# Start-up and first-window schedule of a hand-synchronised attention + MoE kernel: separate context loads, interleaved first groups, weight-split low halves in pieces, two-part fills, per-head row waits

A Trainium2 kernel in raw Bass, reviewed for correctness before it was run.

## The reference

~~~python
import numpy as np
import jax
import jax.numpy as jnp
def _softmax(x, axis=-1):
    return jax.nn.softmax(x, axis=axis)
def _gelu(x):
    return jax.nn.gelu(x, approximate=True)
def _silu(x):
    return jax.nn.silu(x)
def _sigmoid(x):
    return jax.nn.sigmoid(x)
def _layernorm(x, axis=-1, eps=1e-05):
    m = jnp.mean(x, axis=axis, keepdims=True)
    v = jnp.var(x, axis=axis, keepdims=True)
    return (x - m) / jnp.sqrt(v + eps)
def _scatter_add(tgt, idx, src, axis=0):
    return tgt.at[idx].add(src)
def _segment_sum(src, seg, n):
    return jax.ops.segment_sum(src, seg, n)
kernel_name = 'mk_pixart_resid_d1_seqx_r4_c5c29e'
def setup_inputs(seed: int=0):
    np.random.seed(seed)
    _w = jnp.asarray
    def _rec_inputs():
        import jax
        import jax.numpy as jnp
        _rk = jax.random.key(seed)
        x = -0.0002928 + 1 * jax.random.normal(jax.random.fold_in(_rk, 1), (8, 256, 512), jnp.float32)
        _lenS = 256 - jax.random.randint(jax.random.fold_in(_rk, 7), (8,), 0, max(1, 256 // 4) + 1, jnp.int32)
        _lenS2 = 256 - jax.random.randint(jax.random.fold_in(_rk, 8), (8,), 0, max(1, 256 // 4) + 1, jnp.int32)
        _ctx_2048P = jax.random.normal(jax.random.fold_in(_rk, 11), (8, 16, 512), jnp.float32)
        _ctx_2048c = jax.random.dirichlet(jax.random.fold_in(_rk, 511), 0.3 * jnp.ones((16,), jnp.float32), (8, 256))
        _ctx_2048t = jnp.einsum('bsk,bkd->bsd', _ctx_2048c, _ctx_2048P)
        _ctx_2048t = _ctx_2048t * jax.lax.rsqrt(jnp.mean(jnp.square(_ctx_2048t)) + 1e-12) * 0.953939
        ctx_2048 = -1.39393e-06 + 0.999914 * (_ctx_2048t + 0.3 * jax.random.normal(jax.random.fold_in(_rk, 611), (8, 256, 512), jnp.float32))
        itok_B_779_1933 = jax.random.randint(jax.random.fold_in(_rk, 12), (8,), 779, 1934, jnp.int32)
        return (x, ctx_2048, itok_B_779_1933)
    x, ctx_2048, itok_B_779_1933 = _rec_inputs()
    def _L0_xcond_setup():
        import jax, jax.numpy as jnp
        import numpy as np
        NUM_HEADS = 8
        HEAD_DIM = 64
        AVG_K_LENGTH = 20
        SCALE = 1.0 / (HEAD_DIM ** 0.5 * float(np.log(AVG_K_LENGTH)))
        key = jax.random.key(seed)
        k1, k2, k3, k4 = jax.random.split(key, 4)
        B, HD, LQ, LK = (4, NUM_HEADS * HEAD_DIM, 512, 512)
        q = jax.random.normal(k1, (B, HD, LQ), dtype=jnp.float32)
        k = jax.random.normal(k2, (B, HD, LK), dtype=jnp.float32)
        v = jax.random.normal(k3, (B, HD, LK), dtype=jnp.float32)
        k_length = jax.random.randint(k4, (B,), 128, LK + 1, dtype=jnp.int32)
        return {'q': q, 'k': k, 'v': v, 'k_length': k_length}
    _L0_xcond_all = _L0_xcond_setup()
    _L0_xcond_in = {k: v for k, v in _L0_xcond_all.items() if k in ()}
    del _L0_xcond_all
    def _L0_ffn_setup():
        import jax, jax.numpy as jnp
        import numpy as np
        from jax import lax
        DIM = 512
        E = 8
        K = 2
        RANK = 32
        CAP_FACTOR = 1.25
        def gelu(x):
            return jax.nn.gelu(x, approximate=False)
        def _moe_forward(x, gate_w, w1, b1, w2, b2, wd, wu, sw1, sb1, sw2, sb2, swd, swu):
            B, S, D = x.shape
            T = B * S
            cap = max(1, int(T * CAP_FACTOR / E))
            xt = x.reshape(T, D)
            logits = xt @ gate_w
            probs_full = jax.nn.softmax(logits, axis=-1)
            top_p, top_i = lax.top_k(probs_full, K)
            out = jnp.zeros_like(xt)
            for k in range(K):
                e = top_i[:, k]
                w = top_p[:, k]
                onehot = jax.nn.one_hot(e, E, dtype=jnp.int32)
                pos_all = jnp.cumsum(onehot, axis=0) - 1
                pos = jnp.take_along_axis(pos_all, e[:, None], axis=1)[:, 0]
                keep = pos < cap
                pos_c = jnp.where(keep, pos, cap)
                buf = jnp.zeros((E, cap, D), x.dtype).at[e, pos_c].set(xt * keep[:, None].astype(x.dtype), mode='drop')
                h = gelu(jnp.einsum('ecd,edf->ecf', buf, w1) + b1[:, None, :])
                y = jnp.einsum('ecf,efd->ecd', h, w2) + b2[:, None, :]
                a = jnp.einsum('ecr,erd->ecd', gelu(jnp.einsum('ecd,edr->ecr', buf, wd)), wu)
                y = y + a
                tok = y[e, jnp.minimum(pos_c, cap - 1)]
                out = out + tok * keep[:, None].astype(x.dtype) * w[:, None]
            sh = gelu(xt @ sw1 + sb1) @ sw2 + sb2
            sh = sh + gelu(xt @ swd) @ swu
            out = out + 0.2 * sh
            return out.reshape(B, S, D)
        key = jax.random.key(seed)
        ks = jax.random.split(key, 16)
        s = 0.02
        d, h = (DIM, 4 * DIM)
        inp = {'x': jax.random.normal(ks[0], (4, 512, d), dtype=jnp.float32), 'gate_w': jax.random.normal(ks[1], (d, E), dtype=jnp.float32) * s, 'w1': jax.random.normal(ks[2], (E, d, h), dtype=jnp.float32) * s, 'b1': jnp.zeros((E, h), dtype=jnp.float32), 'w2': jax.random.normal(ks[3], (E, h, d), dtype=jnp.float32) * s, 'b2': jnp.zeros((E, d), dtype=jnp.float32), 'wd': jax.random.normal(ks[4], (E, d, RANK), dtype=jnp.float32) * s, 'wu': jax.random.normal(ks[5], (E, RANK, d), dtype=jnp.float32) * s, 'sw1': jax.random.normal(ks[6], (d, h), dtype=jnp.float32) * s, 'sb1': jnp.zeros((h,), dtype=jnp.float32), 'sw2': jax.random.normal(ks[7], (h, d), dtype=jnp.float32) * s, 'sb2': jnp.zeros((d,), dtype=jnp.float32), 'swd': jax.random.normal(ks[8], (d, RANK), dtype=jnp.float32) * s, 'swu': jax.random.normal(ks[9], (RANK, d), dtype=jnp.float32) * s}
        return inp
    _L0_ffn_all = _L0_ffn_setup()
    _L0_ffn_in = {k: v for k, v in _L0_ffn_all.items() if k in ('gate_w', 'w1', 'b1', 'w2', 'b2', 'wd', 'wu', 'sw1', 'sb1', 'sw2', 'sb2', 'swd', 'swu')}
    del _L0_ffn_all
    return {'x': x, 'ctx_2048': ctx_2048, 'itok_B_779_1933': itok_B_779_1933, 'L0_ffn_gate_w': _L0_ffn_in['gate_w'], 'L0_ffn_w1': _L0_ffn_in['w1'], 'L0_ffn_b1': _L0_ffn_in['b1'], 'L0_ffn_w2': _L0_ffn_in['w2'], 'L0_ffn_b2': _L0_ffn_in['b2'], 'L0_ffn_wd': _L0_ffn_in['wd'], 'L0_ffn_wu': _L0_ffn_in['wu'], 'L0_ffn_sw1': _L0_ffn_in['sw1'], 'L0_ffn_sb1': _L0_ffn_in['sb1'], 'L0_ffn_sw2': _L0_ffn_in['sw2'], 'L0_ffn_sb2': _L0_ffn_in['sb2'], 'L0_ffn_swd': _L0_ffn_in['swd'], 'L0_ffn_swu': _L0_ffn_in['swu']}
def reference(x, ctx_2048, itok_B_779_1933, L0_ffn_gate_w, L0_ffn_w1, L0_ffn_b1, L0_ffn_w2, L0_ffn_b2, L0_ffn_wd, L0_ffn_wu, L0_ffn_sw1, L0_ffn_sb1, L0_ffn_sw2, L0_ffn_sb2, L0_ffn_swd, L0_ffn_swu):
    import jax
    import jax.numpy as jnp
    def _L0_xcond_ref(q, k, v, k_length):
        import jax, jax.numpy as jnp
        import numpy as np
        NUM_HEADS = 8
        HEAD_DIM = 64
        AVG_K_LENGTH = 20
        SCALE = 1.0 / (HEAD_DIM ** 0.5 * float(np.log(AVG_K_LENGTH)))
        b, hd, lq = q.shape
        lk = k.shape[-1]
        d = hd // NUM_HEADS
        qh = q.reshape(b, NUM_HEADS, d, lq)
        kh = k.reshape(b, NUM_HEADS, d, lk)
        vh = v.reshape(b, NUM_HEADS, d, lk)
        s = SCALE * jnp.log(k_length.astype(jnp.float32))[:, None, None, None]
        attn = jnp.einsum('bhdq,bhdk->bhqk', qh, kh)
        attn = jax.nn.softmax(s * attn, axis=-1)
        out = jnp.einsum('bhqk,bhdk->bhdq', attn, vh)
        return out.reshape(b, hd, lq)
    def _L0_ffn_ref(x, gate_w, w1, b1, w2, b2, wd, wu, sw1, sb1, sw2, sb2, swd, swu):
        import jax, jax.numpy as jnp
        import numpy as np
        from jax import lax
        DIM = 512
        E = 8
        K = 2
        RANK = 32
        CAP_FACTOR = 1.25
        def gelu(x):
            return jax.nn.gelu(x, approximate=False)
        def _moe_forward(x, gate_w, w1, b1, w2, b2, wd, wu, sw1, sb1, sw2, sb2, swd, swu):
            B, S, D = x.shape
            T = B * S
            cap = max(1, int(T * CAP_FACTOR / E))
            xt = x.reshape(T, D)
            logits = xt @ gate_w
            probs_full = jax.nn.softmax(logits, axis=-1)
            top_p, top_i = lax.top_k(probs_full, K)
            out = jnp.zeros_like(xt)
            for k in range(K):
                e = top_i[:, k]
                w = top_p[:, k]
                onehot = jax.nn.one_hot(e, E, dtype=jnp.int32)
                pos_all = jnp.cumsum(onehot, axis=0) - 1
                pos = jnp.take_along_axis(pos_all, e[:, None], axis=1)[:, 0]
                keep = pos < cap
                pos_c = jnp.where(keep, pos, cap)
                buf = jnp.zeros((E, cap, D), x.dtype).at[e, pos_c].set(xt * keep[:, None].astype(x.dtype), mode='drop')
                h = gelu(jnp.einsum('ecd,edf->ecf', buf, w1) + b1[:, None, :])
                y = jnp.einsum('ecf,efd->ecd', h, w2) + b2[:, None, :]
                a = jnp.einsum('ecr,erd->ecd', gelu(jnp.einsum('ecd,edr->ecr', buf, wd)), wu)
                y = y + a
                tok = y[e, jnp.minimum(pos_c, cap - 1)]
                out = out + tok * keep[:, None].astype(x.dtype) * w[:, None]
            sh = gelu(xt @ sw1 + sb1) @ sw2 + sb2
            sh = sh + gelu(xt @ swd) @ swu
            out = out + 0.2 * sh
            return out.reshape(B, S, D)
        return _moe_forward(x, gate_w, w1, b1, w2, b2, wd, wu, sw1, sb1, sw2, sb2, swd, swu)
    x = x + _L0_xcond_ref(_layernorm(x, axis=-1), ctx_2048, ctx_2048, itok_B_779_1933)
    x = x + _L0_ffn_ref(_layernorm(x, axis=-1), L0_ffn_gate_w, L0_ffn_w1, L0_ffn_b1, L0_ffn_w2, L0_ffn_b2, L0_ffn_wd, L0_ffn_wu, L0_ffn_sw1, L0_ffn_sb1, L0_ffn_sw2, L0_ffn_sb2, L0_ffn_swd, L0_ffn_swu)
    return x
_drawn_inputs = setup_inputs
def setup_inputs(seed=0):
    import zlib
    import numpy as np
    out = dict(_drawn_inputs(seed))
    spreads = {'L0_ffn_b1': (0.0, 0.734),
     'L0_ffn_b2': (0.0, 0.387),
     'L0_ffn_sb1': (0.0, 0.8),
     'L0_ffn_sb2': (0.0, 0.545)}
    factors = {'L0_ffn_wd': 8.0, 'L0_ffn_wu': 8.0, 'L0_ffn_swd': 8.0, 'L0_ffn_swu': 8.0}
    for name, (base, spread) in spreads.items():
        noise = np.random.default_rng([zlib.crc32(name.encode()), seed]).standard_normal(out[name].shape)
        drawn = base * np.exp(spread * noise) if base else spread * noise
        out[name] = jnp.asarray(drawn.astype(out[name].dtype))
    for name, factor in factors.items():
        out[name] = (out[name] * factor).astype(out[name].dtype)
    return out
~~~

## The kernel before

This version passed the check below.

Parts that the change does not touch are left out, as marked.

~~~python
from contextlib import ExitStack
import concourse.bass as bass
from concourse import mybir
import numpy as np
F32 = mybir.dt.float32
BF16 = mybir.dt.bfloat16
I32 = mybir.dt.int32
ALU = mybir.AluOpType
ACT = mybir.ActivationFunctionType
X_AXIS = mybir.AxisListType.X
P = 128
B, C, L = 8, 256, 512
T, D = B * C, L
HEADS, HD = 8, 32
GROUPS = T // P
GH = P // HD
QT = L // P
UNITS = GH * QT
SCALE = 1.0 / (64 ** 0.5 * float(np.log(20)))
EPS = 1e-5
E, TOPK, RANK = 8, 2, 32
F = 4 * D
CAP = int(T * 1.25 / E)
SLOTS = TOPK * CAP
CH = SLOTS // P
KB, FB = D // P, F // P
PASS = 256
GPP = PASS // P
PASSES = GROUPS // GPP
DROPPED = 1 << 14
STACK = 6
WIDE = RANK * 3
NX, NS = 4, 4
NPH = 8
NST = 3
WINDOWS = GROUPS // 2
EARLY = 8
EARLY_GROUPS = GROUPS - 4
HP = P // TOPK
def over(stream):
    return next(stream, "over") == "over"
def work_order():
    plan = []
    def add(*unit):
        plan.append(unit)
    def prepare(g):
        for name, gaps in (("stats", 1), ("aggr", 1), ("rstd", 4), ("norm", 1), ("x_hi", 1), ("x_lo", 1), ("c_lo", 1), ("bounce", 1)):
            add(name, g)
# ... lines 49 to 81 left out
    def max_rows(g):
        add("rows", g)
        for h in range(GH):
            yield
            add("row", g, h)
    def scores(first, last):
        for n in range(first, last):
            add("score", n // UNITS, n % UNITS)
# ... lines 90 to 101 left out
    def route(part):
# ... lines 103 to 107 left out
        for k in range(10):
            add("slot", part, k)
            yield
    def scatter(first, last):
        for g in range(first, last):
            for k in range(TOPK):
                add("scatter", g, k)
                yield
    def one_of(streams, n=1):
        for _ in range(n):
            while streams and over(streams[0]):
                streams.pop(0)
    def open_window(w):
# ... lines 121 to 129 left out
        n = 0
        while chain:
            n += 1
            one_of(chain, 2)
            one_of(downs, 2 if n < 8 else 1)
            if n > 1:
                one_of(earlier)
            if n < 5:
                next(score, None)
            one_of(placed)
        if w < WINDOWS:
            add("turn_v", 2 * w + 1)
            add("load", 2 * w + 2) if 2 * w + 2 < GROUPS else None
        one_of(earlier, 9)
        last, rows = [tokens(b)], [rows2(b)]
        while last:
            one_of(last)
            one_of(rows)
            one_of(downs, 2)
        one_of(rows, 3)
        one_of(downs, 99)
        for _ in score:
            pass
        if w < WINDOWS:
            add("parts", 2 * w)
            if 2 * w + 3 < GROUPS:
                add("load", 2 * w + 3)
    def scores_and_up(w):
        a = 2 * w
        score = scores((a + 1) * UNITS, (a + 2) * UNITS)
        rows = max_rows(a)
        for n, _ in enumerate(shared_up(w - 1)):
            if n >= 3:
                next(rows, None)
            next(score, None)
        for _ in score:
            pass
        add("parts", a + 1)
    def exponentials_and_down(w):
        downs = [shared_down(w - 1, 0)] if w else []
        for k, g in enumerate((2 * w, 2 * w + 1)):
            score = iter(())
            if k == 1:
                side = [average(g - 1), norm2(g - 1), rows2(g - 1)]
            elif w < WINDOWS - 1:
                side = [prepare(n) for n in (g + 2, g + 3)]
                if w == 0:
                    score = scores(UNITS, 2 * UNITS)
            else:
                side = []
            values = []
            rows = max_rows(g + 1)
            for i in range(UNITS):
                add("exp", g, i)
                next(score, None)
                if k == 0 and w and i >= 4:
                    next(rows, None)
                if w == 0 and k * UNITS + i in (2, 14, 18, 22, 26):
                    add("w_split", 3 + (2, 14, 18, 22, 26).index(k * UNITS + i))
                if i >= 4 * k:
                    one_of(side, 3 if k and i < 6 else 2)
                if w == WINDOWS - 1:
                    if early:
                        one_of(early, 4)
                    else:
                        one_of(placed)
                if k == 1 and i >= UNITS - EARLY and g + 1 < GROUPS:
                    add("score", g + 1, i - (UNITS - EARLY))
                if i % 2:
                    one_of(downs)
                if i % GH == 1 and (i > GH or k == 1):
                    values = [value_step(g * QT + i // GH - 1)]
                if i % GH in (1, 3):
                    one_of(values)
            if k == 0 and w == 0:
                add("parts", 1)
                for _ in rows:
                    pass
            while side:
                one_of(side)
        one_of(downs, 99)
    def beside(*streams):
        streams = list(streams)
        while streams:
            streams = [s for s in streams if not over(s)]
            yield
    add("load", 0)
    add("load", 1)
    add("small")
    add("w_load", 0)
    for _ in prepare(0):
        pass
    add("w_load", 1)
    for _ in prepare(1):
        pass
    add("fills")
    for k in range(2, 8):
        add("w_load", k)
    add("rank_load")
    add("w_split", 0)
    for i, _ in enumerate(scores(0, UNITS)):
        if i in (0, 4):
            add("turn_v", i // 4)
        if i in (6, 12):
            add("load", 1 + i // 6)
        if i in (2, 8):
            add("w_split", 1 + i // 8)
    add("scales")
    add("parts", 0)
    for _ in max_rows(0):
        pass
    early, placed = [], []
    exponentials_and_down(0)
    add("wd", E)
    for w in range(1, WINDOWS):
        open_window(w)
        if w == 1:
            add("b2_parts")
            add("wu", E)
        scores_and_up(w)
        if w == WINDOWS - 1:
            add("start_routing")
            early, placed = [route(0)], [scatter(0, EARLY_GROUPS)]
        exponentials_and_down(w)
    open_window(WINDOWS)
    one_of(placed, 99)
    routing = [route(1)]
    for _ in shared_up(7):
        one_of(routing, 3)
    one_of(routing, 99)
    for _ in scatter(EARLY_GROUPS, GROUPS):
        pass
# ... lines 262 to 309 left out
def build(nc, x, ctx_in, itok, gate_w, w1, b1, w2, b2, wd, wu, sw1, sb1, sw2, sb2, swd, swu, out):
    stack = ExitStack()
    with stack:
        def sb(name, shape, dt):
            return stack.enter_context(nc.sbuf_tensor(name, shape, dt))
        def sem(name):
            return stack.enter_context(nc.semaphore(name))
# ... lines 317 to 320 left out
        parts_dram = nc.dram_tensor("split_parts", [2, 4, P, L], BF16, kind="Internal").ap()
        xn_rows = nc.dram_tensor("normed_rows", [T + P, 2 * D], BF16, kind="Internal").ap()
        table = nc.dram_tensor("slot_table", [E * SLOTS, 2], I32, kind="Internal").ap()
# ... lines 324 to 368 left out
        QS = [at(f"QS{i}", [P, GH, L], BF16, 2) for i in range(NS)]
        KS = [at(f"KS{i}", [P, GH, L], BF16, 2) for i in range(NS)]
        VT = [at(f"VT{i}", [P, L], F32, 4) for i in range(2)]
# ... lines 372 to 378 left out
        MS = at("MS", [P, UNITS, HD], BF16, 2)
# ... lines 380 to 414 left out
        PB = stack.enter_context(nc.psum_tensor("banks", [P, 8, 512], F32))
# ... lines 416 to 454 left out
        CONSTANTS, FILLS = 9, NS + 3
# ... lines 456 to 496 left out
            return 8 + j + 1
        def sync_program(sp):
            dma = nc.sync.dma_start
            for unit in plan:
                kind = unit[0]
                if kind == "load":
                    g = unit[1]
                    rows = slice(P * g, P * g + P)
                    if g >= NX:
                        sp.wait_ge(s_x2, g - NX + 1)
                        sp.wait_ge(s_x1st[g % NX], 16 * (g // NX))
                    dma(xin[g % NX][:, :], x_rows[rows, :]).then_inc(s_x[g % NX], 16)
                    if g >= 2:
                        sp.wait_ge(s_clo, g - 1)
                        sp.wait_ge(s_khi, g - 1)
                        sp.wait_ge(s_vt, g - 1)
                    dma(cin[g % 2][:, :], ctx_rows[rows, :]).then_inc(s_c[g % 2], 16)
                elif kind == "small":
                    dma(scale_i[:, :], itok.rearrange("(a b) -> a b", a=1).partition_broadcast(P).rearrange("p a b -> p (a b)")).then_inc(s_small, 16)
                    dma(gate[:, :, :], gate_w.rearrange("(k p) e -> p k e", p=P)).then_inc(s_small, 16)
                    dma(b1rows[:, :], b1.rearrange("e (c p) -> (e c) p", p=P)).then_inc(s_small, 16)
                    dma(sb1rows[:, :], sb1.rearrange("(c p) -> c p", p=P)).then_inc(s_small, 16)
                    dma(b2f[0:E, :], b2).then_inc(s_small, 16)
                    dma(b2f[E:E + 1, :], sb2.rearrange("(a d) -> a d", a=1)).then_inc(s_small, 16)
                elif kind == "bounce":
                    g = unit[1]
                    s = g % NS
                    if g >= NS:
                        sp.wait_ge(s_st, UNITS * (g - NS + 1))
                    sp.wait_ge(s_xlo, g + 1)
                    sp.wait_ge(s_clo, g + 1)
                    sp.wait_ge(s_khi, g + 1)
                    if g >= 2:
                        sp.wait_ge(s_stack[(g - 2) % NS], 16 * STACK * ((g - 2) // NS + 1))
                    dma(parts_dram[g % 2].rearrange("a p c -> p a c"), split[g % 2][:, :, :]).then_inc(s_parts, 16)
                    sp.wait_ge(s_parts, 16 * (g + 1))
                    for dst, parts in ((QS[s], (0, 1, 0)), (KS[s], (2, 2, 3))):
                        if g == 0 and dst is KS[0]:
                            continue
                        for k, which in enumerate(parts):
                            dma(dst[HD * k:HD * k + HD, :, :],
                                parts_dram[g % 2, which].rearrange("(h p) c -> p h c", p=HD)).then_inc(s_stack[s], 16)
                elif kind == "w_load":
                    n = unit[1]
                    w, q = (sw1, n) if n < 4 else (sw2, n - 4)
                    src = (w.rearrange("(k p) f -> p k f", p=P)[:, :, q * 512:q * 512 + 512] if n < 4
                           else w.rearrange("(k p) d -> p k d", p=P)[:, q * 4:q * 4 + 4, :])
                    dma(hstage[n].rearrange("p (a w) -> p a w", w=512), src).then_inc(s_hstage[n], 16)
                elif kind == "rank_load":
                    dma(wdf[:, :, :], swd.rearrange("(k p) r -> p k r", p=P)).then_inc(s_wd, 16)
                    for j in range(3):
                        dma(wuf[j * RANK:(j + 1) * RANK, :], swu).then_inc(s_wu, 16)
                elif kind == "wd" and unit[1] < E:
                    e = unit[1]
                    sp.wait_ge(s_wdc, nth[unit] - 1)
                    dma(wdf[:, :, :], wd[e].rearrange("(k p) r -> p k r", p=P)).then_inc(s_wd, 16)
                elif kind == "wu":
                    e = unit[1]
# ... lines 555 to 578 left out
                elif kind == "experts":
                    sp.wait_ge(s_pv, GROUPS * QT)
                    sp.wait_ge(s_exp, GROUPS * UNITS)
                    sp.wait_ge(s_logit, GROUPS)
                    sp.wait_ge(s_xt, GROUPS)
# ... lines 584 to 607 left out
        def pool_program(pool):
            gp.memset(ident[:, :], 0.0).then_inc(s_pool, 1)
            pool.wait_ge(s_pool, 1)
            gp.affine_select(out=ident[:, :], in_=ident[:, :], compare_op=ALU.not_equal, fill=1.0,
                             base=0, pattern=[[-1, P]], channel_multiplier=1).then_inc(s_pool, 1)
            pool.wait_ge(s_pool, 2)
            gp.tensor_copy(identb[:, :], ident[:, :]).then_inc(s_pool, 1)
            gp.memset(before[:, :], 0.0).then_inc(s_pool, 1)
            pool.wait_ge(s_pool, 4)
            gp.affine_select(out=before[:, :], in_=before[:, :], compare_op=ALU.is_ge, fill=1.0,
                             base=0, pattern=[[-1, P]], channel_multiplier=1).then_inc(s_pool, 1)
            gp.memset(ones[:, :], 1.0).then_inc(s_pool, 1)
            gp.memset(ones_f[:, :], 1.0).then_inc(s_pool, 1)
            gp.memset(half[:, :], -0.5).then_inc(s_pool, 1)
            gp.memset(MS[:, :, :], 0.0).then_inc(s_pool, 1)
            pool.wait_ge(s_pool, CONSTANTS)
            stores = 0
            for unit in plan:
                kind = unit[0]
                if kind == "rstd":
                    g = unit[1]
                    pool.wait_ge(s_eps, g + 1)
                    gp.tensor_tensor(mv[:, 0, 3:4], mv[:, 0, 2:3], half[:, :], ALU.pow).then_inc(s_rstd, 1)
                elif kind == "rstd2":
                    g = unit[1]
                    pool.wait_ge(s_eps2, g + 1)
                    gp.tensor_tensor(mv[:, 1, 3:4], mv[:, 1, 2:3], half[:, :], ALU.pow).then_inc(s_rstd2, 1)
                elif kind == "fills":
                    pool.wait_ge(s_clo, 2)
                    for i in range(NS):
                        gp.memset(KS[i][96:P, :, :], 1.0).then_inc(s_fills, 1)
                        pool.wait_ge(s_fills, i + 1)
                    gp.memset(wus[96:P, :], 0.0).then_inc(s_fills, 1)
                    pool.wait_ge(s_fills, NS + 1)
                    for i in range(2):
                        gp.memset(low[i][96:P, :], 1.0).then_inc(s_fills, 1)
                        pool.wait_ge(s_fills, NS + 2 + i)
                elif kind == "w_split":
                    n = unit[1]
                    q = n % 4
                    dst_hi, dst_lo = (w1h, w1l) if n < 4 else (w2h, w2l)
                    cols = (slice(None), slice(q * 512, q * 512 + 512)) if n < 4 else (slice(q * 4, q * 4 + 4), slice(None))
                    pool.wait_ge(s_whi, n + 1)
                    whole, hi, lo = (hstage[n].rearrange("p (a w) -> p a w", w=512), dst_hi[:, cols[0], cols[1]],
                                     dst_lo[:, cols[0], cols[1]])
                    for a in range(4):
                        gp.tensor_tensor(lo[:, a], whole[:, a], hi[:, a], ALU.subtract).then_inc(s_wlog, 1)
                elif kind == "y":
                    _, p, c = unit
                    g = p * GPP + c
                    pool.wait_ge(s_y, g + 1)
                    pool.wait_ge(s_x1st[g % NX], 16 * (g // NX + 1))
                    gp.dma_start(out[P * g:P * g + P, :], yout[g % 3][:, :], accum_op=ALU.add).then_inc(s_yst[g % 3], 16)
                    stores += 1
                elif kind == "start_routing":
                    pool.wait_ge(s_st, UNITS * (GROUPS - 2))
                    gp.iota(rank_of_e[:, :], pattern=[[-1, E]], base=E, channel_multiplier=0,
                            allow_small_or_imprecise_dtypes=True).then_inc(s_iota, 1)
                    gp.iota(first_slot[:, :], pattern=[[SLOTS, E]], base=0, channel_multiplier=0,
                            allow_small_or_imprecise_dtypes=True).then_inc(s_iota, 1)
                    gp.memset(empty[:, :, 1], 0).then_inc(s_iota, 1)
                    gp.iota(empty[:, :, 0], pattern=[[0, E * CH]], base=T, channel_multiplier=1).then_inc(s_iota, 1)
                    for k in range(TOPK):
                        gp.iota(entry[:, :, k, 0], pattern=[[P, GROUPS]], base=0, channel_multiplier=1).then_inc(s_iota, 1)
                    gp.memset(zrows[:, :], 0.0).then_inc(s_iota, 1)
                elif kind == "scatter":
                    _, g, k = unit
# ... lines 675 to 681 left out
                elif kind == "gather":
# ... lines 683 to 693 left out
                    for c in range(CH):
                        gp.indirect_dma_start(out=xg[:, c, :], out_offset=None, in_=xn_rows,
                                              in_offset=bass.IndirectOffsetOnAxis(ap=slots[:, e, c, 0:1], axis=0),
                                              bounds_check=T + P - 1, oob_is_err=True).then_inc(s_gather, 16)
                elif kind == "e_y":
                    _, e, c = unit
# ... lines 700 to 706 left out
        def act_program(act):
            act.wait_ge(s_pool, CONSTANTS)
            for unit in plan:
                kind = unit[0]
                if kind == "x_hi":
                    g = unit[1]
                    if g >= 2:
                        act.wait_ge(s_stack[(g - 2) % NS], 16 * STACK * ((g - 2) // NS + 1))
                    act.wait_ge(s_c[g % 2], 16 * (g // 2 + 1))
                    ac.activation(split[g % 2][:, 2, :], cin[g % 2][:, :], ACT.Copy).then_inc(s_khi, 1)
                elif kind == "bounce" and unit[1] == 0:
                    act.wait_ge(s_parts, 16)
                    for k, which in enumerate((2, 2, 3)):
                        ac.dma_start(KS[0][HD * k:HD * k + HD, :, :],
                                     parts_dram[0, which].rearrange("(h p) c -> p h c", p=HD)).then_inc(s_stack[0], 16)
                elif kind == "fills":
                    act.wait_ge(s_scale, 1)
                    ac.activation(scales[:, :], scale_f[:, :], ACT.Ln).then_inc(s_act, 1)
                elif kind == "turn_v":
                    g = unit[1]
                    act.wait_ge(s_vt, g + 1)
                    if g >= 2:
                        act.wait_ge(s_pv, QT * (g - 1))
                    ac.activation(VT[g % 2][:, :], bank(4), ACT.Copy).then_inc(s_vtc, 1)
                elif kind == "row":
                    _, g, h = unit
                    if h == 0:
                        act.wait_ge(s_rows, g + 1)
                    ac.activation(QS[g % NS][96:P, h, :], bank(3 if g % 2 else 4)[HD * h:HD * h + HD, :],
                                  ACT.Copy).then_inc(s_row, 1)
                elif kind == "exp":
                    _, g, i = unit
# ... lines 739 to 742 left out
                    if n >= NPH:
                        act.wait_ge(s_pv, (n - NPH) // GH + 1)
                    ac.activation(prob[n % NPH], bank(score_bank[unit]), ACT.Exp,
                                  scale=scales[:, g // 2:g // 2 + 1]).then_inc(s_exp, 1)
                elif kind == "turn":
                    g = unit[1]
# ... lines 749 to 753 left out
                elif kind == "w_split":
                    n = unit[1]
                    q = n % 4
                    dst = w1h[:, :, q * 512:q * 512 + 512] if n < 4 else w2h[:, q * 4:q * 4 + 4, :]
                    act.wait_ge(s_hstage[n], 16)
                    if n == 4:
                        act.wait_ge(s_wlog, 16)
                    ac.activation(dst, hstage[n].rearrange("p (a w) -> p a w", w=512), ACT.Copy).then_inc(s_whi, 1)
                elif kind == "rank":
# ... lines 763 to 768 left out
                elif kind == "up":
# ... lines 770 to 772 left out
                    if p == 0 and fb == 0:
                        act.wait_ge(s_wlog, 28)
                    if n >= 4:
                        act.wait_ge(s_hl, n - 3)
# ... lines 777 to 840 left out
                elif kind == "e_y":
# ... lines 842 to 847 left out
                    ac.activation(yout[n % 3][:, :], bank(4 + (e * CH + c) % 2), ACT.Copy,
                                  scale=slots[:, e, c, 1:2].bitcast(F32)).then_inc(s_y, 1)
        def half_of(ap, j=None):
            if j is None:
                return ap[:, 0:CAP].rearrange("p (c r) -> p c r", r=HP)
# ... lines 853 to 855 left out
        E_TURN = [(4, 5)] + [(6, 7)] * (E - 1)
# ... lines 857 to 860 left out
        def dve_program(dve):
# ... lines 862 to 867 left out
            for unit in plan:
# ... lines 869 to 882 left out
                elif kind in ("rstd", "rstd2"):
                    k = int(kind == "rstd2")
                    dve.wait_ge(s_dve, mark_stat)
                    dv.tensor_scalar(mv[:, k, 2:3], mv[:, k, 1:2], EPS, None, ALU.add).then_inc(s_eps2 if k else s_eps, 1)
                elif kind == "norm":
                    g = unit[1]
                    dve.wait_ge(s_rstd, g + 1)
                    link(dv.tensor_scalar(xn[:, :], xin[g % NX][:, :], mv[:, 0, 0:1], mv[:, 0, 3:4], ALU.subtract, ALU.mult))
                elif kind == "x_hi":
                    g = unit[1]
                    if g >= 2:
                        dve.wait_ge(s_stack[(g - 2) % NS], 16 * STACK * ((g - 2) // NS + 1))
                    dve.wait_ge(s_dve, chain)
                    link(dv.tensor_copy(split[g % 2][:, 0, :], xn[:, :]))
                elif kind == "x_lo":
                    g = unit[1]
                    dve.wait_ge(s_dve, chain)
                    dv.tensor_tensor(split[g % 2][:, 1, :], xn[:, :], split[g % 2][:, 0, :], ALU.subtract).then_inc(s_xlo, 1)
                elif kind == "c_lo":
                    g = unit[1]
                    dve.wait_ge(s_khi, g + 1)
                    dve.wait_ge(s_c[g % 2], 16 * (g // 2 + 1))
                    dv.tensor_tensor(split[g % 2][:, 3, :], cin[g % 2][:, :], split[g % 2][:, 2, :], ALU.subtract).then_inc(s_clo, 1)
                elif kind == "fills":
                    dve.wait_ge(s_small, 96)
                    dv.tensor_copy(scale_f[:, :], scale_i[:, :]).then_inc(s_scale, 1)
                elif kind == "scales":
                    dve.wait_ge(s_act, 1)
                    dv.tensor_scalar(scales[:, :], scales[:, :], SCALE, None, ALU.mult).then_inc(s_scale, 1)
                    dve.wait_ge(s_bias, 1)
                    dv.tensor_copy(b1cols[:, :], bank(5)[:, 0:P]).then_inc(s_biasc, 1)
                    dv.tensor_copy(sb1cols[:, :], bank(5)[:, P:P + FB]).then_inc(s_biasc, 1)
                elif kind == "b2_parts":
                    link(dv.tensor_copy(b2parts[:, 0, :], b2f[:, :]))
                    dve.wait_ge(s_dve, chain)
                    link(dv.tensor_tensor(b2f[:, :], b2f[:, :], b2parts[:, 0, :], ALU.subtract))
                    dve.wait_ge(s_dve, chain)
                    link(dv.tensor_copy(b2parts[:, 1, :], b2f[:, :]))
                    dve.wait_ge(s_dve, chain)
                    dv.tensor_tensor(b2parts[:, 2, :], b2f[:, :], b2parts[:, 1, :], ALU.subtract).then_inc(s_b2, 1)
                elif kind == "score":
                    _, g, i = unit
                    dve.wait_ge(s_score, nth[unit])
                    dv.reduce_max(rowmax[g % 2][:, i:i + 1], bank(score_bank[unit]), X_AXIS).then_inc(s_max, 1)
                elif kind == "parts":
                    g = unit[1]
                    dve.wait_ge(s_max, UNITS * (g + 1))
                    if g:
                        dve.wait_ge(s_rows, g)
                    mx = rowmax[g % 2][:, :]
                    link(dv.tensor_scalar(MS[:, :, 0], mx, -1.0, None, ALU.mult))
                    dve.wait_ge(s_dve, chain)
                    dv.scalar_tensor_tensor(MS[:, :, 1], mx, -1.0, MS[:, :, 0], ALU.mult, ALU.subtract).then_inc(s_ms, 1)
                elif kind == "den":
                    _, g, q = unit
# ... lines 938 to 952 left out
                elif kind == "norm2":
# ... lines 954 to 957 left out
                    dv.tensor_scalar(x2s[g % 2][:, :], xin[g % NX][:, :], mv[:, 1, 0:1], mv[:, 1, 3:4],
                                     ALU.subtract, ALU.mult).then_inc(s_x2, 1)
                elif kind == "x2_hi":
                    g = unit[1]
# ... lines 962 to 966 left out
                elif kind == "x2_lo":
                    g = unit[1]
                    dve.wait_ge(s_dve, mark_x2)
                    dv.tensor_tensor(x2r[g % 2][:, 1, :], x2s[g % 2][:, :], x2r[g % 2][:, 0, :], ALU.subtract).then_inc(s_x2r, 1)
                elif kind == "gate":
                    g = unit[1]
                    p, col = g // GPP, g % GPP * P
                    dve.wait_ge(s_x2tc, g + 1)
                    if g == 0:
                        dve.wait_ge(s_wlog, 20)
                    if p >= 2:
                        dve.wait_ge(s_up, up_no(p - 2, FB - 1))
                    link(dv.tensor_copy(xth[p % 2][:, :, col:col + P], x2t[:, :, :]))
                    mark_xt = chain
                elif kind == "xt_lo":
# ... lines 982 to 984 left out
                    dv.tensor_tensor(xtl[p % 2][:, :, col:col + P], x2t[:, :, :], xth[p % 2][:, :, col:col + P],
                                     ALU.subtract).then_inc(s_xt, 1)
                elif kind == "logit":
                    g = unit[1]
# ... lines 989 to 1003 left out
                elif kind == "wu":
# ... lines 1005 to 1009 left out
                    dve.wait_ge(s_dve, chain)
                    dv.tensor_tensor(wus[64:96, :], wuf[64:96, :], wus[64:96, :], ALU.subtract).then_inc(s_wuc, 1)
                elif kind in ("rank", "e_rank"):
                    m, total = (unit[1], PASS) if kind == "rank" else (PASSES + unit[1], SLOTS)
# ... lines 1014 to 1019 left out
                    dv.tensor_tensor(o[HD:2 * HD, 0:total], lowf[HD:2 * HD, 0:total], o[HD:2 * HD, 0:total],
                                     ALU.subtract).then_inc(s_low, 1)
                elif kind == "up":
                    _, p, fb = unit
                    n = p * FB + fb
                    h_out = hf[n % 2][:, n % 4 // 2 * PASS:][:, 0:PASS]
                    if p < PASSES - 1:
                        if n == 0:
                            dve.wait_ge(s_wlog, 28)
                        dve.wait_ge(s_hha, n + 1)
                    else:
# ... lines 1031 to 1034 left out
                        dve.wait_ge(s_dve, chain)
                    dv.tensor_tensor(shl[:, fb, :], h_out, shh[:, fb, :], ALU.subtract).then_inc(s_hl, 1)
                elif kind == "e_up":
                    _, e, fb = unit
# ... lines 1039 to 1043 left out
                    dve.wait_ge(s_dve, chain)
                    dv.tensor_tensor(hl[:, fb, :], hf[n % 2][:, :], hh[:, fb, :], ALU.subtract).then_inc(s_hl, 1)
                elif kind == "e_split":
                    j = unit[1]
                    q = j % 8
                    dve.wait_ge(s_whi, split_no(j))
                    lo, hi = ((w1l[:, :, q * 512:q * 512 + 512], w1h[:, :, q * 512:q * 512 + 512]) if q < 4
                              else (w2l[:, (q - 4) * 4:(q - 4) * 4 + 4, :], w2h[:, (q - 4) * 4:(q - 4) * 4 + 4, :]))
                    dv.tensor_tensor(lo, stage[j % NST][:, :].rearrange("p (a w) -> p a w", w=512), hi, ALU.subtract).then_inc(s_wlo, 1)
                elif kind in ("route", "slot"):
                    part, k = unit[1], unit[2]
# ... lines 1055 to 1061 left out
                    if kind == "route":
# ... lines 1063 to 1066 left out
                        elif k == 1:
                            dve.wait_ge(s_dve, chain)
                            dv.tensor_tensor(some, logits[:, gs, :], wide(red), ALU.subtract).then_inc(s_rsub, 1)
                        elif k == 3:
                            dve.wait_ge(s_rexp, part + 1)
# ... lines 1072 to 1145 left out
        def pe_program(pe):
# ... lines 1147 to 1152 left out
            def shared_bank(unit):
                n = shared_turn[unit]
                if n < 2:
                    pe.wait_ge(s_exp, 2 * UNITS)
                    pe.wait_ge(s_max, 2 * UNITS)
                else:
                    was = shared_unit[n - 2]
# ... lines 1160 to 1167 left out
                n = pair_no(kind, e, k) - 2
                if n < 0:
                    return
                e, k = divmod(n, 1 + FB + KB)
                if k == 0:
                    pe.wait_ge(s_rgelu, PASSES + e + 1)
                elif k <= FB:
                    pe.wait_ge(s_gelu, e_up_no(e, k - 1))
                else:
                    pe.wait_ge(s_ytc, e * KB + k - FB)
            for unit in plan:
                kind = unit[0]
                if kind == "fills":
                    pe.wait_ge(s_small, 96)
                    tr(bank(5)[:, 0:P], b1rows[:, :], ident[:, :])
                    tr(bank(5)[:, P:P + FB], sb1rows[:, :], ident[0:FB, 0:FB]).then_inc(s_bias, 1)
                elif kind == "turn_v":
                    g = unit[1]
                    pe.wait_ge(s_c[g % 2], 16 * (g // 2 + 1))
                    if g % 2:
                        pe.wait_ge(s_vtc, g)
                    elif g:
                        pe.wait_ge(s_max, nth["score", g, EARLY - 1])
                    for t in range(QT):
                        issued = tr(bank(4)[:, t * P:t * P + P], cin[g % 2][:, t * P:t * P + P], ident[:, :])
                    issued.then_inc(s_vt, 1)
                elif kind == "score":
                    _, g, i = unit
                    h, t = divmod(i, QT)
                    s = g % NS
                    if i == 0:
                        pe.wait_ge(s_stack[s], 16 * STACK * (g // NS + 1))
                    if score_bank[unit] in (4, 5) and i == 0:
                        pe.wait_ge(s_den, QT * (g - 1))
# ... lines 1202 to 1209 left out
                    mm(bank(score_bank[unit]), QS[s][0:96, h, t * P:t * P + P], KS[s][0:96, h, :],
                       start=True, stop=True).then_inc(s_score, 1)
                elif kind == "rows":
                    g = unit[1]
# ... lines 1214 to 1220 left out
                        pe.wait_ge(s_vtc, g + 2)
                    for t in range(QT):
                        for h in range(GH):
                            issued = mm(bank(b)[HD * h:HD * h + HD, t * P:t * P + P], MS[:, h * QT + t, :], identb[:, :],
                                        start=True, stop=True)
                    issued.then_inc(s_rows, 1)
                elif kind == "exp":
                    _, g, i = unit
                    t, h = divmod(i, GH)
                    s = g % NS
                    if i == 0 and g < NS:
                        pe.wait_ge(s_fills, g + 1)
                    if i == 0:
                        pe.wait_ge(s_row, GH * (g + 1))
                    was = score_before[unit]
                    if was[0] == "score":
                        pe.wait_ge(s_max, nth[was])
                    else:
                        pe.wait_ge(s_exp, nth[was])
                    mm(bank(score_bank[unit]), KS[s][:, h, t * P:t * P + P], QS[s][:, h, :], start=True, stop=True).then_inc(s_st, 1)
                elif kind == "values":
                    _, g, t, k = unit
                    n0 = g * UNITS + t * GH
                    b_out, b_sum = (2, 3) if g % 2 else (4, 5)
                    if k == 0:
                        pe.wait_ge(s_exp, n0 + GH)
                        if t == 0:
                            pe.wait_ge(s_vtc, g + 1)
                            pe.wait_ge(s_row, GH * (g + 1))
                            if g == 0:
                                pe.wait_ge(s_biasc, 2)
# ... lines 1252 to 1262 left out
                elif kind == "turn":
# ... lines 1264 to 1266 left out
                    if g % 2 == 0 and g + 2 < GROUPS:
                        pe.wait_ge(s_max, nth["score", g + 2, EARLY - 2])
                    for k in range(KB):
                        issued = tr(bank(b)[:, k * P:k * P + P], x2s[g % 2][:, k * P:k * P + P], ident[:, :])
# ... lines 1271 to 1290 left out
                elif kind == "up":
                    _, p, fb = unit
                    if p == 0 and fb == 0:
                        pe.wait_ge(s_whi, 4)
                        pe.wait_ge(s_wlog, 16)
                    b = shared_bank(unit)
                    f0 = fb * P
# ... lines 1298 to 1303 left out
                elif kind == "down":
                    _, p, c, fb = unit
                    cols = slice(c * P, c * P + P)
                    if fb == 0:
                        b_down = shared_bank(unit[:3])
                        pe.wait_ge(s_low, p + 1)
                        if p == 0 and c == 0:
                            pe.wait_ge(s_wuc, 1)
                            pe.wait_ge(s_rankb, 48)
                            pe.wait_ge(s_whi, 8)
                            pe.wait_ge(s_wlog, 32)
                        mm(bank(b_down), low[p % 2][:, cols], wus[:, :], start=True, stop=False)
                    if c == 0:
# ... lines 1317 to 1321 left out
                elif kind == "place":
# ... lines 1323 to 1332 left out
                    mm(bank(5 if part else 2)[:, 0:n_all], ones[:, :], earlier[:, first:last, :].rearrange("p g k -> p (g k)"),
                       start=False, stop=True).then_inc(s_place, 1)
                elif kind == "experts":
                    pe.wait_ge(s_pv, GROUPS * QT)
                    pe.wait_ge(s_exp, GROUPS * UNITS)
                    pe.wait_ge(s_logit, GROUPS)
                    pe.wait_ge(s_chosen, 2)
# ... lines 1340 to 1447 left out
_INPUTS = ["x", "ctx_2048", "itok_B_779_1933", "L0_ffn_gate_w", "L0_ffn_w1", "L0_ffn_b1", "L0_ffn_w2", "L0_ffn_b2",
           "L0_ffn_wd", "L0_ffn_wu", "L0_ffn_sw1", "L0_ffn_sb1", "L0_ffn_sw2", "L0_ffn_sb2", "L0_ffn_swd", "L0_ffn_swu"]
def kernel(**inputs):
# ... lines 1451 to 1454 left out
    for name in _INPUTS:
        a = np.ascontiguousarray(inputs[name])
        arrays[f"in_{name}"] = a
        args.append(nc.dram_tensor(f"in_{name}", a.shape, mybir.dt.from_np(a.dtype), kind="ExternalInput").ap())
    out = nc.dram_tensor("out_rows", (T + P, D), F32, kind="ExternalOutput").ap()
# ... lines 1460 to 1463 left out
~~~

## The change

The change shortens the start of the kernel and its first window. Loads of `x` no longer wait behind context loads, the first two groups' preparation overlaps, and four scores of group 1 are issued before group 0's maxima are turned. The Pool engine's low-half subtractions become single pieces (`w_lo`) spread between other units, and only the fills needed by groups 0 and 1 are done early. The tensor engine waits for each head's max row as it needs it instead of for all four.

~~~diff
--- before.py
+++ after.py
@@ -138,9 +138,11 @@
                 next(score, None)
             one_of(placed)
         if w < WINDOWS:
             add("turn_v", 2 * w + 1)
-            add("load", 2 * w + 2) if 2 * w + 2 < GROUPS else None
+            if 2 * w + 2 < GROUPS:
+                add("load", 2 * w + 2)
+                add("c_load", 2 * w + 2)
         one_of(earlier, 9)
         last, rows = [tokens(b)], [rows2(b)]
         while last:
             one_of(last)
@@ -153,8 +155,9 @@
         if w < WINDOWS:
             add("parts", 2 * w)
             if 2 * w + 3 < GROUPS:
                 add("load", 2 * w + 3)
+                add("c_load", 2 * w + 3)
     def scores_and_up(w):
         a = 2 * w
         score = scores((a + 1) * UNITS, (a + 2) * UNITS)
         rows = max_rows(a)
@@ -173,9 +176,9 @@
                 side = [average(g - 1), norm2(g - 1), rows2(g - 1)]
             elif w < WINDOWS - 1:
                 side = [prepare(n) for n in (g + 2, g + 3)]
                 if w == 0:
-                    score = scores(UNITS, 2 * UNITS)
+                    score = scores(UNITS + 4, 2 * UNITS)
             else:
                 side = []
             values = []
             rows = max_rows(g + 1)
@@ -183,10 +186,13 @@
                 add("exp", g, i)
                 next(score, None)
                 if k == 0 and w and i >= 4:
                     next(rows, None)
-                if w == 0 and k * UNITS + i in (2, 14, 18, 22, 26):
-                    add("w_split", 3 + (2, 14, 18, 22, 26).index(k * UNITS + i))
+                if w == 0 and k * UNITS + i in (2, 7, 12, 18, 23):
+                    add("w_split", 3 + (2, 7, 12, 18, 23).index(k * UNITS + i))
+                    lows.append(3 + (2, 7, 12, 18, 23).index(k * UNITS + i))
+                elif lows:
+                    one_of(low_pieces)
                 if i >= 4 * k:
                     one_of(side, 3 if k and i < 6 else 2)
                 if w == WINDOWS - 1:
                     if early:
@@ -212,35 +218,62 @@
         streams = list(streams)
         while streams:
             streams = [s for s in streams if not over(s)]
             yield
-    add("load", 0)
-    add("load", 1)
+    lows = []
+    def low_halves():
+        while True:
+            while not lows:
+                yield
+            n = lows.pop(0)
+            for a in range(4):
+                add("w_lo", n, a)
+                if a < 3:
+                    yield
+            yield
+    low_pieces = [low_halves()]
+    for g in range(2):
+        add("load", g)
+        add("c_load", g)
+    for g in range(2, 4):
+        add("load", g)
     add("small")
+    first, second = prepare(0), prepare(1)
+    for _ in range(9):
+        next(first)
+    for _ in range(7):
+        next(second)
+    for _ in first:
+        pass
     add("w_load", 0)
-    for _ in prepare(0):
+    for _ in second:
         pass
     add("w_load", 1)
-    for _ in prepare(1):
-        pass
-    add("fills")
+    add("fills", 0)
+    for g in range(2, 4):
+        add("c_load", g)
     for k in range(2, 8):
         add("w_load", k)
     add("rank_load")
-    add("w_split", 0)
-    for i, _ in enumerate(scores(0, UNITS)):
+    for i, _ in enumerate(scores(0, UNITS + 4)):
         if i in (0, 4):
             add("turn_v", i // 4)
-        if i in (6, 12):
-            add("load", 1 + i // 6)
-        if i in (2, 8):
-            add("w_split", 1 + i // 8)
-    add("scales")
-    add("parts", 0)
+        if i == 3:
+            add("scales")
+        if i in (5, 9, 14):
+            add("w_split", (5, 9, 14).index(i))
+            lows.append((5, 9, 14).index(i))
+        elif i > 5:
+            one_of(low_pieces)
+        if i == UNITS - 1:
+            add("parts", 0)
     for _ in max_rows(0):
-        pass
+        one_of(low_pieces)
     early, placed = [], []
     exponentials_and_down(0)
+    for _ in range(8):
+        one_of(low_pieces)
+    add("fills", 1)
     add("wd", E)
     for w in range(1, WINDOWS):
         open_window(w)
         if w == 1:
@@ -505,8 +538,11 @@
                     if g >= NX:
                         sp.wait_ge(s_x2, g - NX + 1)
                         sp.wait_ge(s_x1st[g % NX], 16 * (g // NX))
                     dma(xin[g % NX][:, :], x_rows[rows, :]).then_inc(s_x[g % NX], 16)
+                elif kind == "c_load":
+                    g = unit[1]
+                    rows = slice(P * g, P * g + P)
                     if g >= 2:
                         sp.wait_ge(s_clo, g - 1)
                         sp.wait_ge(s_khi, g - 1)
                         sp.wait_ge(s_vt, g - 1)
@@ -538,8 +574,10 @@
                                 parts_dram[g % 2, which].rearrange("(h p) c -> p h c", p=HD)).then_inc(s_stack[s], 16)
                 elif kind == "w_load":
                     n = unit[1]
                     w, q = (sw1, n) if n < 4 else (sw2, n - 4)
+                    if n >= 2:
+                        sp.wait_ge(s_hstage[n - 2], 16)
                     src = (w.rearrange("(k p) f -> p k f", p=P)[:, :, q * 512:q * 512 + 512] if n < 4
                            else w.rearrange("(k p) d -> p k d", p=P)[:, q * 4:q * 4 + 4, :])
                     dma(hstage[n].rearrange("p (a w) -> p a w", w=512), src).then_inc(s_hstage[n], 16)
                 elif kind == "rank_load":
@@ -633,26 +671,27 @@
                     pool.wait_ge(s_eps2, g + 1)
                     gp.tensor_tensor(mv[:, 1, 3:4], mv[:, 1, 2:3], half[:, :], ALU.pow).then_inc(s_rstd2, 1)
                 elif kind == "fills":
                     pool.wait_ge(s_clo, 2)
-                    for i in range(NS):
+                    for i in range(2 * unit[1], 2 * unit[1] + 2):
                         gp.memset(KS[i][96:P, :, :], 1.0).then_inc(s_fills, 1)
                         pool.wait_ge(s_fills, i + 1)
+                    if unit[1] == 0:
+                        continue
                     gp.memset(wus[96:P, :], 0.0).then_inc(s_fills, 1)
                     pool.wait_ge(s_fills, NS + 1)
                     for i in range(2):
                         gp.memset(low[i][96:P, :], 1.0).then_inc(s_fills, 1)
                         pool.wait_ge(s_fills, NS + 2 + i)
-                elif kind == "w_split":
-                    n = unit[1]
+                elif kind == "w_lo":
+                    _, n, a = unit
                     q = n % 4
                     dst_hi, dst_lo = (w1h, w1l) if n < 4 else (w2h, w2l)
                     cols = (slice(None), slice(q * 512, q * 512 + 512)) if n < 4 else (slice(q * 4, q * 4 + 4), slice(None))
                     pool.wait_ge(s_whi, n + 1)
                     whole, hi, lo = (hstage[n].rearrange("p (a w) -> p a w", w=512), dst_hi[:, cols[0], cols[1]],
                                      dst_lo[:, cols[0], cols[1]])
-                    for a in range(4):
-                        gp.tensor_tensor(lo[:, a], whole[:, a], hi[:, a], ALU.subtract).then_inc(s_wlog, 1)
+                    gp.tensor_tensor(lo[:, a], whole[:, a], hi[:, a], ALU.subtract).then_inc(s_wlog, 1)
                 elif kind == "y":
                     _, p, c = unit
                     g = p * GPP + c
                     pool.wait_ge(s_y, g + 1)
@@ -718,9 +757,9 @@
                     act.wait_ge(s_parts, 16)
                     for k, which in enumerate((2, 2, 3)):
                         ac.dma_start(KS[0][HD * k:HD * k + HD, :, :],
                                      parts_dram[0, which].rearrange("(h p) c -> p h c", p=HD)).then_inc(s_stack[0], 16)
-                elif kind == "fills":
+                elif kind == "fills" and unit[1] == 0:
                     act.wait_ge(s_scale, 1)
                     ac.activation(scales[:, :], scale_f[:, :], ACT.Ln).then_inc(s_act, 1)
                 elif kind == "turn_v":
                     g = unit[1]
@@ -902,9 +941,9 @@
                     g = unit[1]
                     dve.wait_ge(s_khi, g + 1)
                     dve.wait_ge(s_c[g % 2], 16 * (g // 2 + 1))
                     dv.tensor_tensor(split[g % 2][:, 3, :], cin[g % 2][:, :], split[g % 2][:, 2, :], ALU.subtract).then_inc(s_clo, 1)
-                elif kind == "fills":
+                elif kind == "fills" and unit[1] == 0:
                     dve.wait_ge(s_small, 96)
                     dv.tensor_copy(scale_f[:, :], scale_i[:, :]).then_inc(s_scale, 1)
                 elif kind == "scales":
                     dve.wait_ge(s_act, 1)
@@ -1176,9 +1215,9 @@
                 else:
                     pe.wait_ge(s_ytc, e * KB + k - FB)
             for unit in plan:
                 kind = unit[0]
-                if kind == "fills":
+                if kind == "fills" and unit[1] == 0:
                     pe.wait_ge(s_small, 96)
                     tr(bank(5)[:, 0:P], b1rows[:, :], ident[:, :])
                     tr(bank(5)[:, P:P + FB], sb1rows[:, :], ident[0:FB, 0:FB]).then_inc(s_bias, 1)
                 elif kind == "turn_v":
@@ -1229,10 +1268,10 @@
                     t, h = divmod(i, GH)
                     s = g % NS
                     if i == 0 and g < NS:
                         pe.wait_ge(s_fills, g + 1)
-                    if i == 0:
-                        pe.wait_ge(s_row, GH * (g + 1))
+                    if t == 0:
+                        pe.wait_ge(s_row, GH * g + h + 1)
                     was = score_before[unit]
                     if was[0] == "score":
                         pe.wait_ge(s_max, nth[was])
                     else:
~~~

## The check

The check is the build for the chip, then a run in the instruction-level simulator with its race detector on. The run must end, and the outputs must be finite and agree with the reference within bounds. The ways it can end:

A. it passes
B. a data race: two accesses to the same memory (SBUF, PSUM or DRAM) that nothing orders, a PSUM bank conflict among them
C. a semaphore race: a wait that different increments can meet, or an increment or clear that is not ordered with a wait and can change what the wait sees
D. deadlock or hang: instructions wait on each other for ever, whether the build finds the cycle, the simulator stops, or the run times out
E. NaN or inf turns up in an output or on the way
F. wrong values: finite, but they differ from the reference by more than the check allows
G. a read of memory that was never written or still holds another tile's data, or an access out of bounds
H. the build refuses the kernel: no space, an operand or instruction that the hardware rules do not allow, or a check of the builder such as low-precision accumulation
I. the chip stops the program with an error

## The review, before the run

Every engine walks the same plan in order. A wait is therefore safe from deadlock if its producer stands earlier in the plan. The forward waits are the ones to work out.

**Forward wait 1, least trusted: ACT `w_split` 4 needs `act.wait_ge(s_wlog, 16)`.**
- `elif lows:` stalls the piece stream, because `lows.pop(0)` empties the list after the first piece. At step 3 only `w_lo(3,0)` is added, and steps 4 to 6 add nothing.
- `w_split` 4 stands at step 7, and `w_lo(3,1..3)` follow at steps 8 to 10. ACT thus waits on later Pool units.
- With two advances of `side` per step, Pool's units up to `w_lo(3,3)` are `rstd(2)` (step 1), `w_lo(3,0)`, `rstd(3)` (step 6), then the three pieces.
- `rstd(3)` needs DVE through step 6: maxima up to `score(1,10)`, `norm(2)` and `c_lo(2)`. Those need ACT only through `x_hi(2)` at step 3 and exponentials no later than step 7, all ahead of `w_split` 4. There is no cycle.

**Piece count.**
- Startup emits `w_lo` 0 to 2 completely, the last at i=19.
- Window 0 finishes 3 at step 10, 4 at 15, 5 at 21 and 6 at 26, with (7,0) at 27. The trailing `range(8)` loop adds (7,1..3).
- The total is 32 in ascending order, so thresholds 16, 20, 28 and 32 keep their meaning. All pieces precede window 1, where `gate`, `up` and `down` wait. Each piece waits `s_whi >= n + 1`.

**Forward wait 2: `c_load` 2 and 3 wait on `s_vt` before `turn_v` is planned.**
- `turn_v(0)` needs `score(0,0)`, whose stacks come from `bounce(0)`, already issued on SP and ACT. It also needs `small`, issued earlier.
- `turn_v(1)` follows `score(0,4)`. Before it, ACT needs no weight stage, since `w_split` 0 is at i=5 and `hstage[0]`, `hstage[1]` are issued before `c_load`. `w_split` 2 at i=14 can wait for SP.
- `cin` reuse is still guarded by `s_clo`, `s_khi` and `s_vt`.

**Interleaved preparation.**
- Nine advances of `first` reach `x_lo(0)`; seven of `second` reach `norm(1)`. The single `xn` is therefore overwritten only after `x_lo(0)`: `norm(1)` waits for `s_rstd`, which Pool raises behind `s_eps` from a vector instruction planned after `x_lo(0)`.
- `mv` is rewritten after `norm(0)`. Pool's `rstd(1)` is gated by `s_eps`, behind that linked instruction.
- `c_lo(0)` does not touch `xn`. `x_hi(1)` waits for the latest `chain`, which is `norm(1)`.
- `bounce(0)` still waits for `s_xlo`, `s_clo` and `s_khi`.

**Fills.**
- Part 0 gives `s_fills` 1 and 2; part 1 gives 3 to 7. `exp(2,0)` wants 3 and part 1 is planned before window 1.
- The late memset of `KS[2]` and `KS[3]` covers partitions 96 to 127. The bounce DMAs and score matmuls use 0 to 95.
- All four engines' handlers were adapted, and Pool's `continue` is at the plan-loop level.

**Per-head wait.**
- `GH * g + h + 1` at t=0 covers exactly `QS[:, h, :]`. Later t values are covered.
- The row bank (3 or 4) is next overwritten by `values`, which keeps the full `s_row` wait.

**Scores.**
- Startup emits 20 and window 0 the other 12, in order, so `nth` and `s_max` agree. `parts` 0 follows `score(0,15)`.
- `parts(1)` follows all 32, and its `s_max` wait orders `rows(1)` after every one of these scores.
- Bank assignment is in code not shown. The waits use `score_before`, which appears to be derived from plan order. This is the remaining uncertainty.

**Other.**
- Loads 2 and 3 are first uses of `xin[2]` and `xin[3]`.
- `scales` at i=3 needs `s_act` and `s_bias`, both earlier. Bank 5 stays guarded by `s_biasc`.
- The new `s_hstage[n - 2]` waits have one producer each.
- Arithmetic, buffers and semaphore count are unchanged.

Chances: A 79%, B 7%, C 2%, D 6%, E 1%, F 2%, G 1%, H 1%, I 1%.

Forecast: A

## The result

The version failed with a data race.

~~~text
RaceCondition: Serialization hazard (Pool instruction with Q7 core 6 writing SBUF partitions 96-111 then Pool instruction with Q7 core 0 writing SBUF partitions 96-111): the earlier instruction is Pool instruction #53 and engine Pool is only synchronized with Pool instructions through #36 when the current instruction issues; two Q7 cores both reading, or both writing, the same 16 SBUF partitions at the same time can corrupt data and hang the Pool engine (seen on trn2 hardware). Make the Pool engine wait for the earlier instruction's completion before it issues the current one.
Earlier instruction:
I-890 :  PL TensorTensor wait:S[s_whi]>=8 out=[dt.bfloat16@w2l_set+7680:[[8192, 128], [1, 512]]] in=[dt.float32@late_stage_71_set+1536:[[2048, 128], [1, 512]], dt.bfloat16@w2h_set+7680:[[8192, 128], [1, 512]]] op=AluOpType.subtract  update:S[s_wlog]++1
Current instruction:
I-892 :  PL Memset wait:S[s_clo]>=2 out=[dt.bfloat16@KS2_67_set+196608:[[2048, 32], [1, 2048]]] mode=Const constant=16256  update:S[s_fills]++1
~~~

## The repair

A later version passed the same check. Against the failing version:

~~~diff
--- before.py
+++ after.py
@@ -665,19 +665,22 @@
                 if kind == "rstd":
                     g = unit[1]
                     pool.wait_ge(s_eps, g + 1)
                     gp.tensor_tensor(mv[:, 0, 3:4], mv[:, 0, 2:3], half[:, :], ALU.pow).then_inc(s_rstd, 1)
                 elif kind == "rstd2":
                     g = unit[1]
                     pool.wait_ge(s_eps2, g + 1)
                     gp.tensor_tensor(mv[:, 1, 3:4], mv[:, 1, 2:3], half[:, :], ALU.pow).then_inc(s_rstd2, 1)
                 elif kind == "fills":
-                    pool.wait_ge(s_clo, 2)
+                    if unit[1] == 0:
+                        pool.wait_ge(s_clo, 2)
+                    else:
+                        pool.wait_ge(s_wlog, 32)
                     for i in range(2 * unit[1], 2 * unit[1] + 2):
                         gp.memset(KS[i][96:P, :, :], 1.0).then_inc(s_fills, 1)
                         pool.wait_ge(s_fills, i + 1)
                     if unit[1] == 0:
                         continue
                     gp.memset(wus[96:P, :], 0.0).then_inc(s_fills, 1)
                     pool.wait_ge(s_fills, NS + 1)
                     for i in range(2):
                         gp.memset(low[i][96:P, :], 1.0).then_inc(s_fills, 1)
~~~

## Why

**The fault.** The second part of the fills was moved behind the weight-split pieces, but its entry wait stayed `pool.wait_ge(s_clo, 2)`. That wait no longer orders the memsets after the Pool work just before them.

**The two instructions named**
- The earlier one writes `w2l_set+7680`. A `w2l` row has 16 × 512 = 8192 elements, so 7680 = 15 × 512 is block 15. It waits `S[s_whi]>=8`, which makes it `w_lo` with n = 7, a = 3, the last of the 32 pieces.
- The current one is the memset of `KS[2][96:P, :, :]`, since 196608 = 96 × 2048. It is the first instruction of `fills` part 1.

**Why they are adjacent.** In window 0, `lows` is empty after (7,0) at step 27. The trailing `for _ in range(8): one_of(low_pieces)` therefore adds (7,1), (7,2) and (7,3), and `add("fills", 1)` follows directly. Pool has nothing between (7,3) and the memset except the wait on `s_clo`. That wait was already met when part 0 ran.

**Why it is a hazard although the bytes differ.** `w2l` and `KS[2]` are different tensors. The piece covers all 128 partitions, and the message puts core 6 on partitions 96-111. The memset starts at partition 96, and the message puts core 0 on the same 96-111. The Trainium skill's "GPSIMD Engine Reference" says consecutive Pool instructions are no barrier between cores: each starts its next share when its own last one is done. Core 0 can therefore write partitions 96-111 while core 6 still writes there. Pieces do not conflict with each other, since all start at partition 0 and cover the same partitions.

**Why it was safe before.** `fills` stood before every `w_split`. Earlier Pool work was the constants, closed by `pool.wait_ge(s_pool, CONSTANTS)`, and `rstd` of groups 0 and 1. `s_clo` reaching 2 means the vector engine had passed `norm(1)`, which waits on `s_rstd`. So `s_clo >= 2` happened to prove all prior Pool work complete. That still holds for part 0, which is planned before `w_split` 0.

**"Only synchronized ... through #36".** A likely reading: Pool's wait `s_whi >= 8` proves that the scalar engine passed `w_split` 4, which waited `s_wlog >= 16`. That covers the pieces through (3,3). After it come 16 pieces and, if group 0's `norm2` adds one `rstd2`, one more Pool instruction. That is 17 = 53 − 36. The body of `norm2` is left out, so this is inference.

**The repair.** Part 0 keeps `s_clo`, and part 1 waits `pool.wait_ge(s_wlog, 32)`. Every piece increments `s_wlog` by one on completion, which joins all eight cores. The 32nd increment comes from the flagged instruction. All 32 pieces precede `fills` 1 in the plan, so the wait can always be met.

This is a real ordering, not a silenced check, and the repaired version passed. The repair touches nothing else, so the earlier loads, interleaved preparation, per-head `s_row` waits and extra scores did not have to change for the check to pass. A bound of 31 would leave the last piece uncovered (not run).

Not settled: whether the memsets of part 1 behind the first one would have been reported too, since the tool stopped at the first.

## On a chip

Possibly: the tool's message says that two Q7 cores writing the same 16 partitions at once can corrupt data and hang the Pool engine, as seen on trn2 hardware, and the Trainium skill's "GPSIMD Engine Reference" confirms that consecutive Pool instructions do not hold the cores back from each other. The skill page itself measures only stale reads between cores, so the write-against-write harm rests on the message. How often this program would hit it is not shown.

## The review in hindsight

The review derived both halves of the fault without joining them. Its piece count says "The trailing `range(8)` loop adds (7,1..3)", which puts three Pool writes right before `add("fills", 1)`.

The fills paragraph then closed the matter with "The late memset of `KS[2]` and `KS[3]` covers partitions 96 to 127. The bounce DMAs and score matmuls use 0 to 95." That checks overlap of bytes with other engines. It did not check whether Pool's own program order protects Pool from itself. The eight cores are not ordered by it.

The printed code showed the gap. The handler still opened with `pool.wait_ge(s_clo, 2)`, which part 0 had already met, and the pieces wait only on `s_whi`. In this handler every fill is followed by `pool.wait_ge(s_fills, ...)`, a sign that a write starting at partition 96 may have to be kept apart from the Pool instructions around it. Asking which wait proves (7,3) complete would have found none. "All four engines' handlers were adapted" checked that part numbers were handled, not that each wait still meant what it had meant.

The forecast of A was wrong, and B had been given only 7%.

## What to carry to other kernels

When a unit moves later in a plan, ask what its entry wait used to prove and whether it still proves that about the instructions now in front of it. On a semaphore that only counts up, a threshold that the same engine has already waited for adds no order. On Pool, check each instruction against every earlier Pool instruction that starts at another partition and that no wait has proved complete, even when the tensors differ: two Q7 cores may then both read, or both write, the same 16 partitions at the same time, and Pool's program order does not keep them apart. The tool asks for a wait on the earlier instruction's completion.
